# A change to a kernel

A Trainium2 kernel in Tile for eight cores. Each change is traced through the code before it is run; then its result is given, and at the end why.

## The inputs

From the reference program:

~~~python
kernel_name = 'mk_prb_d1_jaxref_r8_ba71ea'
~~~

The reference program's inputs, by name, type and shape, before any split over the cores:

~~~text
L0_attn_x: bfloat16 [4, 512, 256]
L0_attn_pre_norm_w: bfloat16 [256]
L0_attn_w_a: bfloat16 [256, 256]
L0_attn_w_i: bfloat16 [256, 256]
L0_attn_w_v: bfloat16 [256, 256]
L0_attn_out_proj_w: bfloat16 [256, 256]
L0_attn_decay_bias: bfloat16 [256]
L0_attn_ffn_norm_w: bfloat16 [256]
L0_attn_w_gate_up: bfloat16 [256, 2048]
L0_attn_w_down: bfloat16 [1024, 256]
L0_ffn_w_router: bfloat16 [256, 8]
L0_ffn_w_fc: bfloat16 [8, 256, 256]
L0_ffn_w_proj: bfloat16 [8, 256, 256]
~~~

## The kernel

This version passes the check below.

~~~python
from contextlib import ExitStack
import concourse.bass as bass
import concourse.tile as tile
from concourse import mybir
from concourse.libnrt import PhysicalAddress, get_dma_mask_from_physical, logical_to_physical_core_id
BF = mybir.dt.bfloat16
F32 = mybir.dt.float32
ALU = mybir.AluOpType
ACTF = mybir.ActivationFunctionType
ET = mybir.EngineType
HELD = mybir.DependencyInfo(mybir.DependencyClass.Sync, mybir.DependencyReason.DATA)
def input_shard_spec():
    return {"L0_attn_x": (("core_a", "core_b"), "hbm", None)}
def kernel(tc, ins, outs):
    nc = tc.nc
    out = outs[0]
    x = ins["L0_attn_x"].rearrange("b (t p) c -> p (b t) c", p=128)
    groups = [list(range(8))]
    V, A, G, T = nc.vector, nc.scalar, nc.gpsimd, nc.tensor
    with (
        tc.sbuf_pool(name="w", bufs=1) as wp,
        tc.sbuf_pool(name="s", bufs=1) as sp,
        tc.sbuf_pool(name="r", bufs=8) as rp,
        tc.psum_pool(name="ps", bufs=6) as pp,
        tc.psum_pool(name="acc", bufs=1) as accp,
        ExitStack() as es,
        tc.manual_schedule(engines={ET.PE, ET.DVE, ET.Activation, ET.Pool}),
    ):
        def ps(dt=F32):
            if dt == F32:
                return pp.tile([128, 2, 256], F32, name="ps")
            return pp.tile([128, 4, 256], BF, name="ps")
        def sb(shape, dt, name):
            return sp.tile(shape, dt, name=name)
        x_sb = sb([128, 2, 256], BF, "x_sb")
        nc.sync.dma_start(x_sb[:], x)
        wr = wp.tile([128, 2, 8], BF, name="wr")
        vecs = sb([128, 3, 2], BF, "vecs")
        w_aiv = wp.tile([128, 3, 2, 256], BF, name="w_aiv")
        def ld_vec(n, name):
            with nc.allow_non_contiguous_dma("small vectors"):
                nc.sync.dma_start(vecs[:, n, :], ins[name].rearrange("(k p) -> p k", p=128))
        with nc.allow_non_contiguous_dma("small vectors"):
            nc.scalar.dma_start(vecs[:, 0, :], ins["L0_attn_pre_norm_w"].rearrange("(k p) -> p k", p=128))
            nc.scalar.dma_start(wr[:], ins["L0_ffn_w_router"].rearrange("(k p) e -> p k e", p=128))
        for j, n in ((0, "L0_attn_w_a"), (1, "L0_attn_w_i"), (2, "L0_attn_w_v")):
            if j == 1:
                ld_vec(1, "L0_attn_decay_bias")
            nc.sync.dma_start(w_aiv[:, j, :, :], ins[n].rearrange("(k p) d -> p k d", p=128))
        wfc = [wp.tile([128, 2, 2, 256], BF, name=f"wfc{q}") for q in range(4)]
        wpj = [wp.tile([128, 2, 2, 256], BF, name=f"wpj{q}") for q in range(4)]
        wo = wp.tile([128, 2, 256], BF, name="wo")
        wgu = [wp.tile([128, 2, 2, 512], BF, name=f"wgu{h}") for h in range(2)]
        wd = wp.tile([128, 8, 256], BF, name="wd")
        def ld_fc(q):
            nc.sync.dma_start(wfc[q][:], ins["L0_ffn_w_fc"][2 * q : 2 * q + 2].rearrange("e (k p) d -> p e k d", p=128))
        def ld_pj(q):
            return nc.sync.dma_start(wpj[q][:], ins["L0_ffn_w_proj"][2 * q : 2 * q + 2].rearrange("e (k p) d -> p e k d", p=128))
        ld_fc(0); ld_fc(1); ld_fc(2); ld_pj(0); ld_fc(3)
        nc.sync.dma_start(wo[:], ins["L0_attn_out_proj_w"].rearrange("(k p) d -> p k d", p=128))
        ld_pj(1)
        ld_vec(2, "L0_attn_ffn_norm_w")
        gu = ins["L0_attn_w_gate_up"].rearrange("(k p) (g h c) -> p k g h c", p=128, g=2, h=2)
        def ld_gu(h, after=None):
            for k in range(2):
                for g in range(2):
                    ld = nc.sync.dma_start(wgu[h][:, k, g], gu[:, k, g, h, :])
                    if after is not None:
                        tc.add_manual_dep(ld.ins, after.ins.name, HELD)
        ld_gu(0)
        states = sb([128, 8, 2], F32, "states")
        every = [sb([128, 7, 256], BF, f"every{t}") for t in range(2)]
        cc = es.enter_context(tc.collective(replica_groups=groups, shared_outs=[states[:], every[0][:], every[1][:]], sems=3))
        dm = sb([128, 512], BF, "dm")
        V.memset(dm[:], 0.0)
        tiny = sb([128, 8], F32, "tiny")
        V.memset(tiny[:], 0.5)
        ones = sb([128, 128], BF, "ones")
        G.memset(ones[:], 1.0)
        ident = sb([128, 128], BF, "ident")
        G.affine_select(out=ident[:], in_=ones[:], compare_op=ALU.is_equal, fill=0.0, base=0, pattern=[[-1, 128]], channel_multiplier=1)
        eps5 = sb([128, 1], F32, "eps5")
        G.memset(eps5[:], 1e-5)
        eps11 = sb([128, 1], F32, "eps11")
        G.memset(eps11[:], 1e-11)
        eps6 = sb([128, 1], F32, "eps6")
        G.memset(eps6[:], 1e-6)
        onef = sb([128, 1], F32, "onef")
        G.memset(onef[:], 1.0)
        d1 = sb([128, 512], F32, "d1")
        G.memset(d1[:], 0.0)
        qx = sb([128, 2, 4], F32, "qx")
        G.memset(qx[:], 1e-10)
        pick = sb([128, 16], F32, "pick")
        G.memset(pick[:], 0.0)
        vf = sb([128, 3, 2], F32, "vf")
        A.activation(tiny[:, 0:1], tiny[:, 1:2], ACTF.Sqrt)
        def dummy(n, cols=512):
            p = ps()
            for _ in range(n):
                T.matmul(p[:].rearrange("p m n -> p (m n)")[:, 0:cols], dm[:, 0:128], dm[:, 0:cols], start=True, stop=True)
        dummy(5)
        pid = G.partition_id()
        idx = nc.s_assert_within(G.snap(pid + 8 - 9 * (pid % 2)), 0, 14)
        G.memset(pick[:, bass.ds(idx, 1)], 1.0)
        tk = [slice(0, 128), slice(128, 256)]
        mv = sb([128, 2, 2], F32, "mv")
        sts = [sb([128, 6], F32, f"st{t}") for t in range(2)]
        for t in range(2):
            V.bn_stats(sts[t][:], x_sb[:, t, :])
        for t in range(2):
            V.bn_aggr(mv[:, t, :], sts[t][:])
        sd = sb([128, 2, 2], F32, "sd")
        rg = sb([128, 2, 2], F32, "rg")
        def transposes(src, pt=None, ts=range(2)):
            pt = ps(BF) if pt is None else pt
            for t in ts:
                for k in range(2):
                    T.transpose(pt[:, k, t * 128 : t * 128 + 128], src[:, t, k * 128 : k * 128 + 128], ident[:])
            return pt
        ptx = transposes(x_sb)
        xT = sb([128, 2, 256], BF, "xT")
        dummy(2)
        V.tensor_copy(xT[:], ptx[:, 0:2, :])
        A.activation(sd[:, 1, :], mv[:, :, 1], ACTF.Sqrt, bias=eps11[:], scale=1.0 + 1e-6)
        A.activation(sd[:, 0, :], mv[:, :, 1], ACTF.Sqrt, bias=eps5[:])
        A.activation(tiny[:, 2:3], tiny[:, 1:2], ACTF.Sigmoid)
        nmean = sb([128, 2], F32, "nmean")
        G.tensor_copy(vf[:, 0], vecs[:, 0])
        w_s = wp.tile([128, 3, 2, 256], BF, name="w_s")
        G.tensor_copy(vf[:, 1], vecs[:, 1])
        for j, k in ((0, 0), (0, 1), (2, 0)):
            G.tensor_scalar(w_s[:, j, k], w_aiv[:, j, k], vf[:, 0, k : k + 1], None, ALU.mult)
        A.activation(w_s[:, 2, 1], w_aiv[:, 2, 1], ACTF.Copy, scale=vf[:, 0, 1:2])
        V.tensor_scalar(nmean[:], mv[:, :, 0], -1.0, None, ALU.mult)
        V.reciprocal(rg[:, 1, :], sd[:, 1, :])
        hb = sb([128, 2, 256], BF, "hb")
        dg = sb([128, 2, 128], BF, "dg")
        for t in range(2):
            V.tensor_scalar(hb[:, t, :], x_sb[:, t, :], mv[:, t, 0:1], rg[:, 1, t : t + 1], ALU.subtract, ALU.mult)
        pth = [ps(BF) for _ in range(2)]
        for t in range(2):
            for k in range(2):
                T.transpose(pth[k][:, 0, tk[t]], hb[:, t, k * 128 : k * 128 + 128], ident[:])
        pl = ps()[:].rearrange("p m n -> p (m n)")
        for t in range(2):
            for k in range(2):
                T.matmul(pl[:, 8 * t : 8 * t + 8], xT[:, k, t * 128 : t * 128 + 128], wr[:, k, :], start=(k == 0), stop=(k == 1))
        for k in range(2):
            T.matmul(pl[:, 16:24], ones[:], wr[:, k, :], start=(k == 0), stop=(k == 1))
        hT = sb([128, 2, 256], BF, "hT")
        V.reciprocal(rg[:, 0, :], sd[:, 0, :])
        for k in range(2):
            V.tensor_scalar(w_s[:, 1, k], w_aiv[:, 1, k], vf[:, 0, k : k + 1], None, ALU.mult)
        for k in range(2):
            V.tensor_copy(hT[:, k, :], pth[k][:, 0, :])
        g1 = sb([128, 2], F32, "g1")
        lr = sb([128, 8], F32, "lr")
        V.tensor_copy(lr[:], pl[:, 16:24])
        V.tensor_mul(g1[:], rg[:, 0, :], sd[:, 1, :])
        lg = sb([128, 2, 8], F32, "lg")
        top = sb([128, 2, 8], F32, "top")
        ge = sb([128, 2, 2, 8], F32, "ge")
        dv = sb([128, 2], F32, "dv")
        w12 = sb([128, 2, 2], F32, "w12")
        wt = sb([128, 2, 8], BF, "wt")
        g2 = sb([128, 2], F32, "g2")
        for t in range(2):
            V.scalar_tensor_tensor(lg[:, t], lr[:], nmean[:, t : t + 1], pl[:, 8 * t : 8 * t + 8], ALU.mult, ALU.add)
        for t in range(2):
            V.max(top[:, t, :], lg[:, t, :])
        V.tensor_sub(dv[:], top[:, :, 0], top[:, :, 1])
        V.tensor_mul(dv[:], dv[:], rg[:, 0, :])
        def proj(j):
            p = ps()
            for m in range(2):
                for k in range(2):
                    T.matmul(p[:, m, :], w_s[:, j, k, m * 128 : m * 128 + 128], hT[:, k, :], start=(k == 0), stop=(k == 1))
            return p
        ac = sb([128, 512], F32, "ac")
        a = sb([128, 512], F32, "a")
        sq = sb([128, 512], F32, "sq")
        cp = sb([128, 512], F32, "cp")
        d1v = d1[:].rearrange("p (c q) -> p c q", q=64)[:, :, 0]
        av = a[:].rearrange("p (c q) -> p c q", q=64)[:, :, 0]
        msl = [slice(0, 256), slice(256, 512)]
        pa = [ps() for _ in range(2)]
        for m in range(2):
            for k in range(2):
                T.matmul(pa[m][:, 0, :], w_s[:, 0, k, m * 128 : m * 128 + 128], hT[:, k, :], start=(k == 0), stop=(k == 1))
            A.activation(a[:, msl[m]], pa[m][:, 0, :], ACTF.Sigmoid, bias=vf[:, 1, m : m + 1])
            G.tensor_scalar(d1v[:, 4 * m : 4 * m + 4], av[:, 4 * m : 4 * m + 4], 1e-10, 1e10, ALU.max, ALU.mult)
            V.tensor_scalar(ac[:, msl[m]], a[:, msl[m]], 1e-10, 1.0, ALU.max, ALU.min)
            if m == 0:
                V.tensor_scalar(dg[:, 0, :], ident[:], g1[:, 0:1], None, ALU.mult)
            if m == 1:
                for j in range(2):
                    V.tensor_tensor(ge[:, j], lg[:], top[:, :, j : j + 1].to_broadcast([128, 2, 8]), ALU.is_ge)
            V.tensor_tensor_scan(cp[:, msl[m]], ac[:, msl[m]], d1[:, msl[m]], 0.0, ALU.mult, ALU.max)
        pi = proj(1)
        pv = proj(2)
        ig = sb([128, 512], F32, "ig")
        A.activation(ig[:], pi[:].rearrange("p m n -> p (m n)"), ACTF.Sigmoid)
        G.tensor_mul(g2[:], g1[:], g1[:])
        for m in range(2):
            G.tensor_mul(sq[:, msl[m]], a[:, msl[m]], a[:, msl[m]])
        for j in range(2):
            A.activation(w12[:, j], dv[:], ACTF.Sigmoid, scale=1.0 - 2.0 * j)
        G.tensor_sub(ge[:, 1], ge[:, 1], ge[:, 0])
        G.tensor_mul(w12[:], w12[:], g2[:].unsqueeze(1).to_broadcast([128, 2, 2]))
        for j in range(2):
            G.tensor_mul(ge[:, j], ge[:, j], w12[:, j, :].unsqueeze(2).to_broadcast([128, 2, 8]))
        G.tensor_add(wt[:], ge[:, 0], ge[:, 1])
        r = [None] * 8
        phs = [None] * 8
        pws = [None] * 4
        rw = [None] * 8
        hw = [None] * 8
        wB = [None] * 4
        acc = [accp.tile([128, 256], F32, name=f"acc{t}") for t in range(2)]
        def fc(e):
            q, j = divmod(e, 2)
            ph = ps()
            for m in range(2):
                for k in range(2):
                    T.matmul(ph[:, m, :], wfc[q][:, j, k, m * 128 : m * 128 + 128], hT[:, k, :], start=(k == 0), stop=(k == 1))
            phs[e] = ph
        def relu(e):
            r[e] = rp.tile([128, 2, 256], BF, name="r")
            A.activation(r[e][:], phs[e][:], ACTF.Relu)
        def wb(q):
            pw = ps()
            for e in range(2):
                for t in range(2):
                    T.matmul(pw[:, e, t * 128 : t * 128 + 128], wt[:, t, 2 * q + e : 2 * q + e + 1].to_broadcast([128, 128]), ident[:], start=True, stop=True)
            pws[q] = pw
        def wcopy(q):
            wB[q] = sb([128, 2, 256], BF, f"wB{q}")
            A.copy(wB[q][:], pws[q][:])
        def rmul(e, eng):
            q, j = divmod(e, 2)
            rw[e] = rp.tile([128, 2, 256], BF, name="rw")
            eng.tensor_mul(rw[e][:], r[e][:], wB[q][:, j, :].unsqueeze(1).to_broadcast([128, 2, 256]))
        def hmul(e):
            hw[e] = rp.tile([128, 2, 256], BF, name="hw")
            V.tensor_mul(hw[e][:], rw[e][:], r[e][:])
        def pj(e, ts=range(2)):
            q, j = divmod(e, 2)
            for t in ts:
                for k in range(2):
                    T.matmul(acc[t][:], hw[e][:, k, t * 128 : t * 128 + 128], wpj[q][:, j, k, :], start=(e == 0 and k == 0), stop=False, skip_group_check=True)
        fc(0); relu(0)
        fc(1); fc(2); fc(3); fc(4)
        wb(0)
        iv = sb([128, 512], F32, "iv")
        w1 = sb([128, 512], F32, "w1")
        u2 = sb([128, 512], F32, "u2")
        s = sb([128, 512], F32, "s")
        yl = sb([128, 2, 256], BF, "yl")
        mine = sb([128, 2], F32, "mine")
        for m in range(2):
            V.tensor_mul(iv[:, msl[m]], ig[:, msl[m]], pv[:, m, :])
        for m in range(2):
            V.scalar_tensor_tensor(w1[:, msl[m]], cp[:, msl[m]], 1.0, iv[:, msl[m]], ALU.min, ALU.mult)
        A.activation(s[:, msl[0]], sq[:, msl[0]], ACTF.Sqrt, bias=onef[:], scale=-1.0)
        A.activation(s[:, msl[1]], sq[:, msl[1]], ACTF.Sqrt, bias=onef[:], scale=-1.0)
        V.tensor_scalar(dg[:, 1, :], ident[:], g1[:, 1:2], None, ALU.mult)
        for m in range(2):
            V.scalar_tensor_tensor(u2[:, msl[m]], s[:, msl[m]], 1e-4, w1[:, msl[m]], ALU.max, ALU.mult)
        for m in range(2):
            V.tensor_tensor_scan(yl[:, m, :], ac[:, msl[m]], u2[:, msl[m]], 0.0, ALU.mult, ALU.add)
        sent = V.tensor_copy(mine[:], yl[:, :, 255])
        relu(1); wcopy(0); relu(2)
        wb(1); wcopy(1)
        relu(3); relu(4)
        cpe = cp[:].rearrange("p (m j q) -> p m j q", m=2, q=64)
        tot = sb([128, 2, 4], F32, "tot")
        G.tensor_scalar(tot[:], cpe[:, :, :, 63], 1e-10, None, ALU.mult)
        for j in range(1, 4):
            G.tensor_mul(qx[:, :, j], qx[:, :, j - 1], tot[:, :, j - 1])
        P = sb([128, 2, 256], BF, "P")
        for m in range(2):
            G.tensor_mul(P[:, m, :].rearrange("p (j q) -> p j q", q=64), cpe[:, m], qx[:, m, :].unsqueeze(2).to_broadcast([128, 4, 64]))
        inc = cc.remote_dma_broadcast_einops(states[:], mine[:], remote_sem=cc.sems[2], repeat="R p f -> S p R f")
        cc.wait_inc(cc.sems[2], inc, acquire=[states[:]])
        tc.add_manual_dep(ld_pj(2).ins, sent.ins.name, HELD)
        ld_gu(1, sent)
        tc.add_manual_dep(ld_pj(3).ins, sent.ins.name, HELD)
        for q in range(2):
            ld = nc.sync.dma_start(wd[:, 4 * q : 4 * q + 4], ins["L0_attn_w_down"][512 * q : 512 * q + 512].rearrange("(k p) d -> p k d", p=128))
            tc.add_manual_dep(ld.ins, sent.ins.name, HELD)
        po = [ps() for _ in range(2)]
        def out_proj(t, y, start):
            for k in range(2):
                T.matmul(po[t][:, 0, :], y[:, k, tk[t]], wo[:, k, :], start=(start and k == 0), stop=(not start and k == 1), skip_group_check=True)
        wb(2); fc(5)
        for t in range(2):
            out_proj(t, yl, True)
        wcopy(2); relu(5)
        fc(6); wb(3)
        for t in range(2):
            T.matmul(po[t][:, 0, :], dg[:, t, :], hb[:, t, :], start=False, stop=False, skip_group_check=True)
        rmul(0, V)
        hmul(0)
        rmul(2, G); rmul(3, G); rmul(4, G)
        s_in = sb([128, 2], F32, "s_in")
        jk = sb([128, 2, 8], F32, "jk")
        yc = sb([128, 2, 256], BF, "yc")
        for m in range(2):
            V.scalar_tensor_tensor(jk[:, m], states[:, :, m], 1.0, pick[:, 0:8], ALU.mult, ALU.mult, accum_out=s_in[:, m : m + 1])
        h2 = sb([128, 2, 256], BF, "h2")
        h2T = sb([128, 2, 256], BF, "h2T")
        ssq = sb([128, 2], F32, "ssq")
        junk = sb([128, 2, 256], BF, "junk")
        r2 = sb([128, 2], F32, "r2")
        for m in range(2):
            V.tensor_scalar(yc[:, m], P[:, m], s_in[:, m : m + 1], None, ALU.mult)
        for t in range(2):
            out_proj(t, yc, False)
        for t in range(2):
            A.activation(junk[:, t, :], po[t][:, 0, :], ACTF.Square, accum_out=ssq[:, t : t + 1])
            A.activation(ssq[:, t : t + 1], ssq[:, t : t + 1], ACTF.Sqrt, bias=eps6[:], scale=1.0 / 256)
        rmul(1, V)
        hmul(1)
        hmul(2)
        pj(0); pj(1); pj(2)
        wcopy(3)
        def trans2(t):
            return transposes(h2, ps(BF), (t,))
        def scale2(t, p):
            V.tensor_tensor(h2T[:, :, tk[t]], p[:, 0:2, tk[t]], vf[:, 2, :].unsqueeze(2).to_broadcast([128, 2, 128]), ALU.mult)
        V.reciprocal(r2[:, 0:1], ssq[:, 0:1])
        V.tensor_copy(vf[:, 2], vecs[:, 2])
        V.tensor_scalar(h2[:, 0, :], po[0][:, 0, :], r2[:, 0:1], None, ALU.mult)
        p0 = trans2(0)
        V.reciprocal(r2[:, 1:2], ssq[:, 1:2])
        A.activation(h2[:, 1, :], po[1][:, 0, :], ACTF.Copy, scale=r2[:, 1:2])
        hmul(3)
        scale2(0, p0)
        relu(6)
        pj(3)
        hmul(4)
        A.activation(tiny[:, 4:5], tiny[:, 1:2], ACTF.Silu)
        acts = [[None] * 2 for _ in range(2)]
        ups = [[None] * 2 for _ in range(2)]
        def gate_up(t, h, mid=None):
            pg, pu = ps(), ps()
            for g, p in ((0, pg), (1, pu)):
                p = p[:].rearrange("p m n -> p (m n)")
                for f in range(4):
                    for k in range(2):
                        T.matmul(p[:, f * 128 : f * 128 + 128], wgu[h][:, k, g, f * 128 : f * 128 + 128], h2T[:, k, tk[t]], start=(k == 0), stop=(k == 1))
            if mid is not None:
                mid()
            sl_ = rp.tile([128, 512], BF, name="silu")
            A.activation(sl_[:], pg[:].rearrange("p m n -> p (m n)"), ACTF.Silu)
            acts[t][h] = sb([128, 512], BF, f"act{t}{h}")
            ups[t][h] = (sl_, pu)
        def act(t, h):
            sl_, pu = ups[t][h]
            V.tensor_mul(acts[t][h][:], sl_[:], pu[:].rearrange("p m n -> p (m n)"))
        def down(t, fs=range(8)):
            for f in fs:
                T.matmul(acc[t][:], acts[t][f // 4][:, (f % 4) * 128 : (f % 4) * 128 + 128], wd[:, f, :], start=False, stop=(f == 7), skip_group_check=True)
        fin = [sb([128, 256], BF, f"fin{t}") for t in range(2)]
        def finish(t):
            V.tensor_add(fin[t][:], acc[t][:], xfs[t][:])
        xfs = [sb([128, 256], F32, f"xf{t}") for t in range(2)]
        def xf_add(t):
            V.tensor_add(xfs[t][:], po[t][:, 0, :], x_sb[:, t, :])
        gate_up(0, 0, lambda: scale2(1, trans2(1)))
        rmul(5, G); rmul(6, G)
        xf_add(0); xf_add(1)
        fc(7); relu(7)
        pj(4)
        hmul(5)
        act(0, 0)
        gate_up(0, 1)
        pj(5)
        hmul(6)
        act(0, 1)
        gate_up(1, 0)
        rmul(7, V)
        hmul(7)
        pj(6)
        act(1, 0)
        gate_up(1, 1)
        act(1, 1)
        pj(7, (0,))
        down(0)
        finish(0)
        pj(7, (1,))
        down(1)
        finish(1)
        outv = out.rearrange("b (h t p) c -> p t (b h) c", h=2, t=2)
        recv = cc.sems
        for arm in tc.SwitchCoreId([ET.Pool, ET.SP], n=128):
            rank = arm.logical % 8
            phys = [logical_to_physical_core_id(arm.logical - rank + r, arm.node_id_4) for r in range(8)]
            masks = [get_dma_mask_from_physical(p, phys[0]) for p in phys]
            if rank == 0:
                cc.wait_entry_barrier(synchronizes=[every[0][:], every[1][:]])
                for t in range(2):
                    nc.sync.dma_start(outv[:, t, 0], fin[t][:])
                    cc.wait_inc(recv[t], sum(m.bit_count() for m in masks[1:]), acquire=[every[t][:]])
                    nc.sync.dma_start(outv[:, t, 1:8], every[t][:])
            else:
                pa = PhysicalAddress.from_phys(phys[0], node_id=arm.node_id_4)
                for t in range(2):
                    cc.remote_dma(every[t][:, rank - 1, :], fin[t][:], remote_sem=recv[t], pid=pa.pnc, routing_id=pa.rid, dma_engine_mask=masks[rank])
~~~

## The check

Each version is built for the chip and then run in the instruction-level simulator with its race detector on. The run must end, and the outputs must be finite and agree with the reference within bounds. A version can fail by a data race, a semaphore race, a deadlock, NaN or inf, wrong values, a read of memory that it has not written, or a refusal by the build. The simulator fills memory that was never written with NaN and refuses most reads of bytes that still belong to an earlier tile. Tile gives a tile its slot at its first write; tiles of one tag take their slots in the order in which the code first writes them, while other ready work may be reordered; a deadlock over slots is found when the kernel is built.

## Change 1, to the kernel above

~~~diff
--- before.py
+++ after.py
@@ -122,18 +122,20 @@
         xT = sb([128, 2, 256], BF, "xT")
         dummy(2)
         V.tensor_copy(xT[:], ptx[:, 0:2, :])
-        A.activation(sd[:, 1, :], mv[:, :, 1], ACTF.Sqrt, bias=eps11[:], scale=1.0 + 1e-6)
+        for t in range(2):
+            A.activation(sd[:, 1, t : t + 1], mv[:, t, 1:2], ACTF.Sqrt, bias=eps11[:], scale=1.0 + 1e-6)
         A.activation(sd[:, 0, :], mv[:, :, 1], ACTF.Sqrt, bias=eps5[:])
         A.activation(tiny[:, 2:3], tiny[:, 1:2], ACTF.Sigmoid)
         nmean = sb([128, 2], F32, "nmean")
         G.tensor_copy(vf[:, 0], vecs[:, 0])
         w_s = wp.tile([128, 3, 2, 256], BF, name="w_s")
-        G.tensor_copy(vf[:, 1], vecs[:, 1])
         for j, k in ((0, 0), (0, 1), (2, 0)):
             G.tensor_scalar(w_s[:, j, k], w_aiv[:, j, k], vf[:, 0, k : k + 1], None, ALU.mult)
+            if j == 0 and k == 0:
+                G.tensor_copy(vf[:, 1], vecs[:, 1])
         A.activation(w_s[:, 2, 1], w_aiv[:, 2, 1], ACTF.Copy, scale=vf[:, 0, 1:2])
-        V.tensor_scalar(nmean[:], mv[:, :, 0], -1.0, None, ALU.mult)
-        V.reciprocal(rg[:, 1, :], sd[:, 1, :])
+        for t in range(2):
+            V.reciprocal(rg[:, 1, t : t + 1], sd[:, 1, t : t + 1])
         hb = sb([128, 2, 256], BF, "hb")
         dg = sb([128, 2, 128], BF, "dg")
         for t in range(2):
@@ -150,10 +152,11 @@
             T.matmul(pl[:, 16:24], ones[:], wr[:, k, :], start=(k == 0), stop=(k == 1))
         hT = sb([128, 2, 256], BF, "hT")
         V.reciprocal(rg[:, 0, :], sd[:, 0, :])
-        for k in range(2):
-            V.tensor_scalar(w_s[:, 1, k], w_aiv[:, 1, k], vf[:, 0, k : k + 1], None, ALU.mult)
+        V.tensor_scalar(nmean[:], mv[:, :, 0], -1.0, None, ALU.mult)
+        V.tensor_scalar(w_s[:, 1, 0], w_aiv[:, 1, 0], vf[:, 0, 0:1], None, ALU.mult)
         for k in range(2):
             V.tensor_copy(hT[:, k, :], pth[k][:, 0, :])
+        V.tensor_scalar(w_s[:, 1, 1], w_aiv[:, 1, 1], vf[:, 0, 1:2], None, ALU.mult)
         g1 = sb([128, 2], F32, "g1")
         lr = sb([128, 8], F32, "lr")
         V.tensor_copy(lr[:], pl[:, 16:24])
@@ -171,52 +174,12 @@
             V.max(top[:, t, :], lg[:, t, :])
         V.tensor_sub(dv[:], top[:, :, 0], top[:, :, 1])
         V.tensor_mul(dv[:], dv[:], rg[:, 0, :])
-        def proj(j):
-            p = ps()
-            for m in range(2):
-                for k in range(2):
-                    T.matmul(p[:, m, :], w_s[:, j, k, m * 128 : m * 128 + 128], hT[:, k, :], start=(k == 0), stop=(k == 1))
-            return p
-        ac = sb([128, 512], F32, "ac")
-        a = sb([128, 512], F32, "a")
-        sq = sb([128, 512], F32, "sq")
-        cp = sb([128, 512], F32, "cp")
-        d1v = d1[:].rearrange("p (c q) -> p c q", q=64)[:, :, 0]
-        av = a[:].rearrange("p (c q) -> p c q", q=64)[:, :, 0]
-        msl = [slice(0, 256), slice(256, 512)]
-        pa = [ps() for _ in range(2)]
-        for m in range(2):
-            for k in range(2):
-                T.matmul(pa[m][:, 0, :], w_s[:, 0, k, m * 128 : m * 128 + 128], hT[:, k, :], start=(k == 0), stop=(k == 1))
-            A.activation(a[:, msl[m]], pa[m][:, 0, :], ACTF.Sigmoid, bias=vf[:, 1, m : m + 1])
-            G.tensor_scalar(d1v[:, 4 * m : 4 * m + 4], av[:, 4 * m : 4 * m + 4], 1e-10, 1e10, ALU.max, ALU.mult)
-            V.tensor_scalar(ac[:, msl[m]], a[:, msl[m]], 1e-10, 1.0, ALU.max, ALU.min)
-            if m == 0:
-                V.tensor_scalar(dg[:, 0, :], ident[:], g1[:, 0:1], None, ALU.mult)
-            if m == 1:
-                for j in range(2):
-                    V.tensor_tensor(ge[:, j], lg[:], top[:, :, j : j + 1].to_broadcast([128, 2, 8]), ALU.is_ge)
-            V.tensor_tensor_scan(cp[:, msl[m]], ac[:, msl[m]], d1[:, msl[m]], 0.0, ALU.mult, ALU.max)
-        pi = proj(1)
-        pv = proj(2)
-        ig = sb([128, 512], F32, "ig")
-        A.activation(ig[:], pi[:].rearrange("p m n -> p (m n)"), ACTF.Sigmoid)
-        G.tensor_mul(g2[:], g1[:], g1[:])
-        for m in range(2):
-            G.tensor_mul(sq[:, msl[m]], a[:, msl[m]], a[:, msl[m]])
-        for j in range(2):
-            A.activation(w12[:, j], dv[:], ACTF.Sigmoid, scale=1.0 - 2.0 * j)
-        G.tensor_sub(ge[:, 1], ge[:, 1], ge[:, 0])
-        G.tensor_mul(w12[:], w12[:], g2[:].unsqueeze(1).to_broadcast([128, 2, 2]))
-        for j in range(2):
-            G.tensor_mul(ge[:, j], ge[:, j], w12[:, j, :].unsqueeze(2).to_broadcast([128, 2, 8]))
-        G.tensor_add(wt[:], ge[:, 0], ge[:, 1])
         r = [None] * 8
         phs = [None] * 8
         pws = [None] * 4
         rw = [None] * 8
         hw = [None] * 8
-        wB = [None] * 4
+        wB = [None] * 2
         acc = [accp.tile([128, 256], F32, name=f"acc{t}") for t in range(2)]
         def fc(e):
             q, j = divmod(e, 2)
@@ -240,7 +203,7 @@
         def rmul(e, eng):
             q, j = divmod(e, 2)
             rw[e] = rp.tile([128, 2, 256], BF, name="rw")
-            eng.tensor_mul(rw[e][:], r[e][:], wB[q][:, j, :].unsqueeze(1).to_broadcast([128, 2, 256]))
+            eng.tensor_mul(rw[e][:], r[e][:], (wB[q][:, j, :] if q < 2 else wB47[:, 2 * q - 4 + j, :]).unsqueeze(1).to_broadcast([128, 2, 256]))
         def hmul(e):
             hw[e] = rp.tile([128, 2, 256], BF, name="hw")
             V.tensor_mul(hw[e][:], rw[e][:], r[e][:])
@@ -249,9 +212,56 @@
             for t in ts:
                 for k in range(2):
                     T.matmul(acc[t][:], hw[e][:, k, t * 128 : t * 128 + 128], wpj[q][:, j, k, :], start=(e == 0 and k == 0), stop=False, skip_group_check=True)
-        fc(0); relu(0)
+        def proj(j):
+            p = ps()
+            for m in range(2):
+                for k in range(2):
+                    T.matmul(p[:, m, :], w_s[:, j, k, m * 128 : m * 128 + 128], hT[:, k, :], start=(k == 0), stop=(k == 1))
+            return p
+        ac = sb([128, 512], F32, "ac")
+        a = sb([128, 512], F32, "a")
+        sq = sb([128, 512], F32, "sq")
+        cp = sb([128, 512], F32, "cp")
+        d1v = d1[:].rearrange("p (c q) -> p c q", q=64)[:, :, 0]
+        av = a[:].rearrange("p (c q) -> p c q", q=64)[:, :, 0]
+        msl = [slice(0, 256), slice(256, 512)]
+        pa = [ps() for _ in range(2)]
+        for m in range(2):
+            for k in range(2):
+                T.matmul(pa[m][:, 0, :], w_s[:, 0, k, m * 128 : m * 128 + 128], hT[:, k, :], start=(k == 0), stop=(k == 1))
+            A.activation(a[:, msl[m]], pa[m][:, 0, :], ACTF.Sigmoid, bias=vf[:, 1, m : m + 1])
+            G.tensor_scalar(d1v[:, 4 * m : 4 * m + 4], av[:, 4 * m : 4 * m + 4], 1e-10, 1e10, ALU.max, ALU.mult)
+            V.tensor_scalar(ac[:, msl[m]], a[:, msl[m]], 1e-10, 1.0, ALU.max, ALU.min)
+            if m == 0:
+                V.tensor_scalar(dg[:, 0, :], ident[:], g1[:, 0:1], None, ALU.mult)
+            if m == 1:
+                for j in range(2):
+                    V.tensor_tensor(ge[:, j], lg[:], top[:, :, j : j + 1].to_broadcast([128, 2, 8]), ALU.is_ge)
+            V.tensor_tensor_scan(cp[:, msl[m]], ac[:, msl[m]], d1[:, msl[m]], 0.0, ALU.mult, ALU.max)
+        pi = proj(1)
+        fc(0)
+        pv = proj(2)
+        ig = sb([128, 512], F32, "ig")
+        A.activation(ig[:], pi[:].rearrange("p m n -> p (m n)"), ACTF.Sigmoid)
+        G.tensor_mul(g2[:], g1[:], g1[:])
+        G.tensor_mul(sq[:, msl[0]], a[:, msl[0]], a[:, msl[0]])
+        for j in range(2):
+            A.activation(w12[:, j], dv[:], ACTF.Sigmoid, scale=1.0 - 2.0 * j)
+        G.tensor_sub(ge[:, 1], ge[:, 1], ge[:, 0])
+        G.tensor_mul(w12[:], w12[:], g2[:].unsqueeze(1).to_broadcast([128, 2, 2]))
+        for j in range(2):
+            G.tensor_mul(ge[:, j], ge[:, j], w12[:, j, :].unsqueeze(2).to_broadcast([128, 2, 8]))
+        G.tensor_add(wt[:], ge[:, 0], ge[:, 1])
+        G.tensor_mul(sq[:, msl[1]], a[:, msl[1]], a[:, msl[1]])
+        relu(0)
         fc(1); fc(2); fc(3); fc(4)
-        wb(0)
+        wb(0); wb(1)
+        pT = ps()
+        for t in range(2):
+            T.matmul(pT[0:4, 0, tk[t]], wt[:, t, 4:8], ident[:], start=True, stop=True)
+        wT = sb([4, 256], BF, "wT")
+        wD = nc.dram_tensor("wD", [4, 256], BF)
+        wB47 = sb([128, 4, 256], BF, "wB47")
         iv = sb([128, 512], F32, "iv")
         w1 = sb([128, 512], F32, "w1")
         u2 = sb([128, 512], F32, "u2")
@@ -263,15 +273,17 @@
         for m in range(2):
             V.scalar_tensor_tensor(w1[:, msl[m]], cp[:, msl[m]], 1.0, iv[:, msl[m]], ALU.min, ALU.mult)
         A.activation(s[:, msl[0]], sq[:, msl[0]], ACTF.Sqrt, bias=onef[:], scale=-1.0)
+        A.copy(wT[:], pT[0:4, 0, :])
+        nc.sync.dma_start(wD[:, :], wT[:])
+        nc.sync.dma_start(wB47[:].rearrange("p e n -> p (e n)"), wD[:, :].rearrange("e n -> (e n)").unsqueeze(0).to_broadcast([128, 1024]))
         A.activation(s[:, msl[1]], sq[:, msl[1]], ACTF.Sqrt, bias=onef[:], scale=-1.0)
-        V.tensor_scalar(dg[:, 1, :], ident[:], g1[:, 1:2], None, ALU.mult)
         for m in range(2):
             V.scalar_tensor_tensor(u2[:, msl[m]], s[:, msl[m]], 1e-4, w1[:, msl[m]], ALU.max, ALU.mult)
-        for m in range(2):
+            if m == 1:
+                V.tensor_scalar(dg[:, 1, :], ident[:], g1[:, 1:2], None, ALU.mult)
             V.tensor_tensor_scan(yl[:, m, :], ac[:, msl[m]], u2[:, msl[m]], 0.0, ALU.mult, ALU.add)
         sent = V.tensor_copy(mine[:], yl[:, :, 255])
-        relu(1); wcopy(0); relu(2)
-        wb(1); wcopy(1)
+        relu(1); wcopy(0); relu(2); wcopy(1)
         relu(3); relu(4)
         cpe = cp[:].rearrange("p (m j q) -> p m j q", m=2, q=64)
         tot = sb([128, 2, 4], F32, "tot")
@@ -293,11 +305,11 @@
         def out_proj(t, y, start):
             for k in range(2):
                 T.matmul(po[t][:, 0, :], y[:, k, tk[t]], wo[:, k, :], start=(start and k == 0), stop=(not start and k == 1), skip_group_check=True)
-        wb(2); fc(5)
+        fc(5)
         for t in range(2):
             out_proj(t, yl, True)
-        wcopy(2); relu(5)
-        fc(6); wb(3)
+        relu(5)
+        fc(6)
         for t in range(2):
             T.matmul(po[t][:, 0, :], dg[:, t, :], hb[:, t, :], start=False, stop=False, skip_group_check=True)
         rmul(0, V)
@@ -324,7 +336,6 @@
         hmul(1)
         hmul(2)
         pj(0); pj(1); pj(2)
-        wcopy(3)
         def trans2(t):
             return transposes(h2, ps(BF), (t,))
         def scale2(t, p):
@@ -384,9 +395,9 @@
         hmul(7)
         pj(6)
         act(1, 0)
+        pj(7, (0,))
         gate_up(1, 1)
         act(1, 1)
-        pj(7, (0,))
         down(0)
         finish(0)
         pj(7, (1,))
@@ -402,6 +413,7 @@
                 cc.wait_entry_barrier(synchronizes=[every[0][:], every[1][:]])
                 for t in range(2):
                     nc.sync.dma_start(outv[:, t, 0], fin[t][:])
+                for t in range(2):
                     cc.wait_inc(recv[t], sum(m.bit_count() for m in masks[1:]), acquire=[every[t][:]])
                     nc.sync.dma_start(outv[:, t, 1:8], every[t][:])
             else:
~~~

### Trace

1. Hunks in order.
- The Sqrt into `sd[:, 1, :]` is split per t.
- `G.tensor_copy(vf[:, 1], ...)` moves into the `w_s` loop.
- `nmean` moves later, and the reciprocal of `sd[:, 1]` is split.
- The two `w_s[:, 1, k]` products go around the `hT` copies.
- The `proj`/`pa`/scan/gating block moves below the helper functions, and `fc(0)` goes between `proj(1)` and `proj(2)`.
- `sq` is split around the gating work.
- `wB` shrinks to two entries, and `rmul` reads `wB47` for q ≥ 2.
- `wb(1)` comes right after `wb(0)`. New are `pT` (tag "ps"), `wT`, `wD` in DRAM and `wB47`, with an ACT copy and two SP DMAs.
- `dg[:, 1]` moves into the `u2` loop.
- `wb(2)`, `wb(3)`, `wcopy(2)` and `wcopy(3)` go.
- `pj(7, (0,))` moves ahead of `gate_up(1, 1)`.
- On rank 0 both output stores of `fin` come before the first `wait_inc`.

2. Early splits. Each `A.activation(sd[:, 1, t : t + 1], mv[:, t, 1:2], ...)` writes one column, and `V.reciprocal(rg[:, 1, t : t + 1], ...)` reads the same column. `hb` needs `rg[:, 1, t]` and `mv[:, t, 0]`, both written above it. The split covers t = 0 and t = 1, so no column stays unwritten.

3. Is `vf[:, 1]` still written before its reader? The Pool copy now follows the first `w_s` product. Its first reader is `A.activation(a..., bias=vf[:, 1, m : m + 1])`, far below in the code, so it is a tracked read of a tile already written. `nmean` is first read by the `lg` instruction, which follows its new place. `w_s[:, 1, 1]` is written before `proj(1)`. These hold.

4. The moved block. `pa`, `proj`, `ge`, `w12` and `wt` keep their own order. `msl`, `ac`, `a` and `cp` are defined before use in the later code. `wB47` is named inside `rmul`, whose first call is `rmul(0, V)`, after `wB47 = sb(...)`. `wB` is indexed only with q = 0 and 1 by `wcopy(0)` and `wcopy(1)`. For e = 4, q = 2 and j = 0 give `wB47` row 0; for e = 7, row 3. Those match columns 4 to 7 of `wt`, so the indices are right.

5. PSUM slots. `pp` has `bufs=6`, and `ps()` names every tile "ps". An F32 tile takes 2 × 256 × 4 = 2048 bytes, one bank; the BF form takes 4 × 256 × 2 = 2048 as well. `accp` adds two tiles of one bank each, so all 8 banks are taken and there is no seventh "ps" slot.

6. First writes, in code order on PE: 1 `dummy(5)`, 2 `ptx`, 3 `dummy(2)`, 4 and 5 `pth`, 6 `pl`, 7 and 8 `pa`, 9 `pi`, 10 `ph0`, 11 `pv`, 12 `ph1`, 13 `ph2`, 14 `ph3`, 15 `ph4`, 16 `pw0`, 17 `pw1`, 18 `pT`.
First trips: tile 7 needs tile 1, which has no reader. Tile 8 can take the slot of `ptx`, read by the `xT` copy, or that of tile 3, which has no reader. Tile 10 needs `pth0`, read by an `hT` copy. None of these waits on later work.

7. Middle trips. Tile 12 (`ph1`) can take the slot of `pl`, last read by the `lg` instructions on DVE. Tiles 13 and 14 need `pa0` and `pa1`, read by the two Sigmoids. Tile 15 needs `pi`, read by the Sigmoid into `ig`. Tile 16 (`pw0`) can take the slot of `ph0`, read by `relu(0)`, which precedes the Sqrt work on ACT. Tile 17 (`pw1`) needs `pv`, read by the two `iv` products on DVE, whose inputs `ig` and `pv` are ready. All can proceed.

8. Tile 18, `pT`. Which earlier tiles are still held when `T.matmul(pT[0:4, 0, tk[t]], wt[:, t, 4:8], ident[:], ...)` needs a slot? Everything through tile 11 can be released. Held are `ph1`, `ph2`, `ph3`, `ph4`, `pw0` and `pw1`: six tiles for six slots. So one of their readers must finish first.

9. Their readers are all on ACT: `relu(1)`, `relu(2)`, `relu(3)`, `relu(4)`, `wcopy(0)` and `wcopy(1)`. ACT's code order is `relu(0)`; Sqrt into `s[:, msl[0]]`; `A.copy(wT[:], pT[0:4, 0, :])`; Sqrt into `s[:, msl[1]]`; then `relu(1); wcopy(0); relu(2); wcopy(1)` and `relu(3); relu(4)`. Every one of the six releases comes after the copy that reads `pT`.

10. Can ACT run `relu(1)` ahead of the copy? `tc.manual_schedule(engines={ET.PE, ET.DVE, ET.Activation, ET.Pool})` names Activation, so its order is the written one, and the Trainium skill's PSUM page says that the ScalarE queue is strict FIFO. PE likewise writes `pT` after `wb(1)`. The cycle is closed: the `pT` matmul waits for a slot, the slot waits for `relu(1)` or a later reader, that reader stands behind `A.copy`, and `A.copy` waits for the `pT` matmul. No timing breaks it.

11. Was the same count safe before? There, `wb(1)` came after `relu(1); wcopy(0); relu(2)` in the code, so at most `ph1` to `ph4` and `pw0` were held when a slot was sought, all with readers not waiting on `pw1`. The new seventh tile, together with `wb(1)` moved up, makes the difference.

12. Remaining places. The `pT` operands are legal: the stationary operand is 128 × 4, the moving one 128 × 128 and the output 4 × 128, inside one bank. `wT` is BF in SBUF, so ACT's write is legal. `wD` is written by one SP DMA and read by the next. The Trainium skill's DMA page says that placing both on one queue does not order a read behind a write, so only a semaphore wait would do. The printed lines hold no explicit dependency for `wD`, and whether the builder tracks this tensor is not shown. This stays an open possible race, met only if the program gets past the build. SBUF: `wB47` of 2048 bytes replaces two `wB` tiles of 1024 bytes each, and `wT` adds 512, so growth is small.

13. Late hunks. `pj(7, (0,))` needs `hw[7]`, written by `hmul(7)` before `act(1, 0)`, and `acc[0]` is still open, since `down(0)` stops it later. On rank 0 both `fin` stores depend on tracked tiles and each `wait_inc` keeps its own `recv[t]`, so the counts are unchanged.

14. Weighing. The slot cycle at `pT` is certain on every schedule that keeps the written order, and it is met while the kernel is built. The `wD` question is only possible and would come later. The forecast is that the build finds a deadlock over the "ps" slots, with `pT` waiting for readers that stand behind its own copy on ACT.

Verdict before the run: it deadlocks (chance of passing: 4 in 100).

### Result

The version deadlocked.

~~~text
concourse.bass_interp.DeadlockException: Deadlock detected!
Tile ps_364 (needed by I-365, InstMatmult from kernel.py::261) is waiting for a slot of tag 'ps' (without tag= or offset=, a tile's tag is its name) of pool 'ps' (bufs=6); all of that tag's slots are held by ps_334, ps_339, ps_344, ps_349, ps_354, ps_359.
If the tiles on a line above must be live at the same time, raise bufs= for their tag or give some of them another tag.
Core 0, ins I-366, InstMatmult from kernel.py::261 deadlocked waiting for instruction I-365, InstMatmult from kernel.py::261 to start in instruction I-366
Core 0, ins I-380, InstTensorCopy from kernel.py::276 deadlocked waiting for instruction I-366, InstMatmult from kernel.py::261 to complete in instruction I-380
Core 0, ins I-380, InstTensorCopy from kernel.py::276 deadlocked waiting for instruction I-365, InstMatmult from kernel.py::261 to complete in instruction I-380
Core 0, ins I-381, InstDMACopy from kernel.py::277 deadlocked waiting for instruction I-380, InstTensorCopy from kernel.py::276 to complete in instruction I-381
Core 0, ins I-382, InstDMACopy from kernel.py::278 deadlocked waiting for instruction I-381, InstDMACopy from kernel.py::277 to complete in instruction I-382
Core 0, ins I-383, InstActivation from kernel.py::279 deadlocked waiting for instruction I-380, InstTensorCopy from kernel.py::276 to start in instruction I-383
Core 0, ins I-386, InstTensorScalarPtr from kernel.py::281 deadlocked waiting for instruction I-383, InstActivation from kernel.py::279 to complete in instruction I-386
Core 0, ins I-387, InstTensorScalarPtr from kernel.py::283 deadlocked waiting for instruction I-386, InstTensorScalarPtr from kernel.py::281 to start in instruction I-387
Core 0, ins I-388, InstTensorScalarPtr from kernel.py::284 deadlocked waiting for instruction I-386, InstTensorScalarPtr from kernel.py::281 to complete in instruction I-388
Core 0, ins I-388, InstTensorScalarPtr from kernel.py::284 deadlocked waiting f
~~~

## Trying a fix

Steps 8 to 10 found it: `ps_364` is `pT`, I-365 its first matmul, and the six holders are `ph1` to `ph4`, `pw0` and `pw1`; I-380 is the copy into `wT`. Writing `pT` before `pw1` lets `pv` free its slot.

~~~diff
--- before.py
+++ after.py
@@ -256,8 +256,9 @@
         relu(0)
         fc(1); fc(2); fc(3); fc(4)
-        wb(0); wb(1)
+        wb(0)
         pT = ps()
         for t in range(2):
             T.matmul(pT[0:4, 0, tk[t]], wt[:, t, 4:8], ident[:], start=True, stop=True)
+        wb(1)
         wT = sb([4, 256], BF, "wT")
         wD = nc.dram_tensor("wD", [4, 256], BF)
~~~

`pT` now takes the slot of `pv` or `ph0`, freed by the `iv` products or by `relu(0)`, so `A.copy` can run and free a slot for `pw1`. Later `ps` tiles wait only on readers earlier in ACT or DVE order. The `wD` risk looks small, since the message shows I-382 waiting for I-381 to complete. What remains is a fault hidden behind the deadlock, in the DRAM broadcast or the late hunks; a pass is the likelier outcome. Chance of passing: 88 in 100.

The patched version passed the check.

The words "lets `pv` free its slot" are not exact: `pv` frees its slot in both versions, and the patch gives `pT` the slot that change 1 gave to `pw1`. The run confirms that the build gets past the slots and that the outputs agree; it does not test the late hunks alone, and the patched version was not run on a chip. The patch cures the fault for the check. It gives up `wb(1)` running ahead of the `pT` matmuls, and `pw1` now waits for a slot that ACT frees. Moving `relu(1)` ahead of `A.copy(wT[:], pT[0:4, 0, :])` would also open the cycle.

## Why change 1 failed

The rule comes from `bufs=6` and `tc.manual_schedule`: when a tile seeks a slot of a full tag, at least one holder must have no use left that waits for that tile, by any path, such as engine order, data or another slot. Before the change only five tiles, `ph1` to `ph4` and `pw0`, came between `ph0` and `pw1`. The sixth slot was that of `pv` or `ph0`, freed by the `iv` products on DVE or by `relu(0)`, and neither waits for `pw1`.

On a chip. The build stops while the instructions are being ordered, so no program exists and nothing reaches a chip.

The trace in hindsight. The forecast was right, and steps 8 to 10 decided it. Step 11 is false in "at most `ph1` to `ph4` and `pw0` were held when a slot was sought": the passing kernel writes `wb(1)` after `relu(1); wcopy(0); relu(2)` in code, but its PE may seek a slot before ACT has run them. With `pv` unread too, six are held; `pv` is then read by DVE, which does not wait on `pw1`. Its "all with readers not waiting on `pw1`" is false too: `relu(3)` and `relu(4)` follow `wcopy(1)`, the reader of `pw1`, in ACT's order. `pw1` is safe there because the sixth slot belongs to `pv` or `ph0`, whose readers do not wait for it; `relu(1)`, `wcopy(0)` and `relu(2)`, which precede `wcopy(1)`, could free a slot as well. Step 12's doubt about `wD` is settled for the build: I-382 waits for I-381 to complete, so the builder orders the two DMAs. The patched version keeps those lines and passed with the race detector on.

To carry over. When a change adds or moves a tile of a full tag under a manual schedule, list the tiles that can be held at each first write it affects. Check that at least one of them has no use left that waits for the tile that seeks the slot, by any path, such as engine order, data or another slot.
